# A change to a kernel

A Trainium2 kernel in raw Bass. Each change is traced through the code before it is run; then its result is given, and at the end why.

## The inputs

The reference program's inputs, by name, type and shape:

~~~text
x: float32 [4, 256, 256]
ctx_1024: float32 [4, 256, 128]
L0_attn_weight_qkv: float32 [768, 256]
L0_attn_weight_out: float32 [256, 256]
L0_xattn_in_proj_w: float32 [256, 128]
L0_xattn_conv_w: float32 [256, 4]
L0_xattn_conv_b: float32 [256]
L0_xattn_x_proj_w: float32 [40, 256]
L0_xattn_dt_proj_w: float32 [256, 8]
L0_xattn_dt_proj_b: float32 [256]
L0_xattn_A_log: float32 [256, 16]
L0_xattn_D: float32 [256]
L0_ffn_w_gate: float32 [1024, 256]
L0_ffn_w_up: float32 [1024, 256]
L0_ffn_w_down: float32 [256, 1024]
~~~

## The kernel

This version passes the check below.

~~~python
import concourse.bass as bass
from concourse import mybir
from contextlib import ExitStack
ALU = mybir.AluOpType
ACT = mybir.ActivationFunctionType
AX = mybir.AxisListType
F32 = mybir.dt.float32
BF16 = mybir.dt.bfloat16
P = 128
L, N, E = 4, 256, 256
H, DH = 16, 16
B, S, DM = 4, 256, 128
DI, DS, DC, DR = 256, 16, 4, 8
FI = 1024
T = L * N
NT = T // P
HALF = DI // P
BT = B * S
BANK = 512
ATT_SCALE = DH ** -0.5
LN_EPS = 1e-5
Q_EPS = 1e-5
MAGIC = 1.5 * 2.0 ** 23
MASKED = -1e30
NPAR = DC + 3 + DS
BC = 2 * DS
GROUPS = ((0, 2), (2, 4), (4, 8))
POOL_TILES = 3
PARTS = 3
def build(nc, xt, x, wqkv, wo, ctxt, inp, par, xproj, dtproj, wgate, wup, wdown, out):
    with ExitStack() as ctx:
        def sb(name, shape, dt=F32):
            return ctx.enter_context(nc.sbuf_tensor(name, shape, dt))
        def psum(name, shape, dt=F32):
            return ctx.enter_context(nc.psum_tensor(name, shape, dt))
        def sem(name):
            return ctx.enter_context(nc.semaphore(name))
        ident = sb("ident", [P, P])
        ident_bf = sb("ident_bf", [P, P], BF16)
        ones = sb("ones", [P, P])
        pick = sb("pick", [PARTS * BC, BC])
        sel = sb("sel", [PARTS * BC, BC, P], BF16)
        magic = sb("magic", [P, 1])
        eps = sb("eps", [P, 1])
        mhalf = sb("mhalf", [P, NT])
        spare = sb("spare", [P, 2])
        d_diag = sb("d_diag", [P, P])
        x_sb = sb("x_sb", [P, NT, E])
        xt_sb = sb("xt_sb", [P, 2, T])
        wqkv_sb = sb("wqkv_sb", [P, 2, 3 * E])
        wo_sb = sb("wo_sb", [P, 2, E])
        ctx_sb = sb("ctx_sb", [DM, BT])
        inp_sb = sb("inp_sb", [DM, DI])
        par_sb = sb("par_sb", [P, HALF, NPAR])
        xproj_sb = sb("xproj_sb", [P, HALF, PARTS * BC + DR])
        dtproj_sb = sb("dtproj_sb", [DR, DI])
        wraw = sb("wraw", [P, 3, 2048])
        wq = sb("wq", [P, 3, 2048], BF16)
        qkv = sb("qkv", [P, NT, 3 * E])
        sc = sb("sc", [P, L, L, 2 * H])
        mx = sb("mx", [P, L, 2 * H])
        den = sb("den", [P, L, 2 * H])
        ot_sb = sb("ot_sb", [P, 2, T])
        x1 = sb("x1", [P, NT, E])
        u = sb("u", [P, HALF, BT])
        delta = sb("delta", [P, HALF, BT])
        du = sb("du", [P, HALF, BT])
        a_neg = sb("a_neg", [P, HALF, DS])
        dt_lo = sb("dt_lo", [DR, BT])
        mid = sb("mid", [PARTS * BC, BT], BF16)
        bc3 = sb("bc3", [PARTS * BC, BT], BF16)
        decay = sb("decay", [P, 2, B, S])
        state = sb("state", [P, 2, BT])
        c_rep = sb("c_rep", [P, 2, BT])
        cs = sb("cs", [P, 2, BT])
        y = sb("y", [P, HALF, BT])
        bn = sb("bn", [P, NT, 6])
        mv = sb("mv", [P, NT, 2])
        vv = sb("vv", [P, NT])
        rstd = sb("rstd", [P, NT])
        wsum = sb("wsum", [P, 3])
        wscale = sb("wscale", [P, 3])
        winv = sb("winv", [P, 3])
        xmax = sb("xmax", [P, NT])
        xs = sb("xs", [P, NT])
        xr = sb("xr", [P, NT])
        gscale = sb("gscale", [P, NT])
        uscale = sb("uscale", [P, NT])
        uscale127 = sb("uscale127", [P, NT])
        hmax = sb("hmax", [P, 2])
        hs = sb("hs", [P, NT])
        nmr = sb("nmr", [P, NT])
        hi = sb("hi", [P, 2])
        hr = sb("hr", [P, 2])
        oscale = sb("oscale", [P, NT])
        prod = [a[:].rearrange("p k (l w) -> p (k l) w", l=2) for a in (state, cs)]
        o_sb = y[:].rearrange("p h (l w) -> p (h l) w", l=2)
        rest = ctx_sb[0:PARTS * BC, :]
        conv = delta
        soft = y
        qflat = qkv[:].rearrange("p t w -> p (t w)")
        sz = qflat[:, 0:2048].rearrange("p (t e) -> p t e", e=E)
        xq = qflat[:, 2048:3072].bitcast(BF16).rearrange("p (t e) -> p t e", e=E)
        xqt = qflat[:, 3072:4096].bitcast(BF16).rearrange("p (e t) -> p e t", e=2)
        hq = qflat[:, 4096:5120].bitcast(BF16).rearrange("p (k o) -> p k o", k=2)
        hqt = qflat[:, 5120:6144].bitcast(BF16).rearrange("p (k j t) -> p k j t", k=2, j=8)
        x2 = x_sb
        xqf = ot_sb[:].rearrange("p h t -> p (h t)").rearrange("p (t e) -> p t e", e=E)
        gate = c_rep
        hid = cs
        qf = state
        fin = decay[:].rearrange("p a b s -> p (a b s)").rearrange("p (t e) -> p t e", e=E)
        p_y = psum("p_y", [P, 2 * BANK])
        p_b = [psum("p_b0", [P, 2 * BANK]), psum("p_b1", [P, 2 * BANK])]
        p_c = psum("p_c", [P, 2 * BANK])
        s_inp, s_ctx0, s_ctx1, s_par, s_proj, s_xt, s_wqkv, s_x, s_wo = map(sem, ["s_inp", "s_ctx0", "s_ctx1", "s_par", "s_proj", "s_xt", "s_wqkv", "s_x", "s_wo"])
        s_wraw = [sem(f"s_wraw{i}") for i in range(3)]
        s_out = sem("s_out")
        s_const = sem("s_const")
        s_sel = sem("s_sel")
        s_masked = sem("s_masked")
        s_dve = sem("s_dve")
        s_act = sem("s_act")
        s_pool = sem("s_pool")
        s_xin = sem("s_xin")
        s_conv = sem("s_conv")
        s_u = sem("s_u")
        s_qkv = sem("s_qkv")
        s_qkv_sb = sem("s_qkv_sb")
        s_xdbl = sem("s_xdbl")
        s_dtlo = sem("s_dtlo")
        s_high = sem("s_high")
        s_bc = sem("s_bc")
        s_dt0 = sem("s_dt0")
        s_dt1 = sem("s_dt1")
        s_soft = sem("s_soft")
        s_wabs = sem("s_wabs")
        s_x2 = sem("s_x2")
        s_gscale = sem("s_gscale")
        s_wscale = sem("s_wscale")
        s_ffn = sem("s_ffn")
        s_os = sem("s_os")
        s_bn = sem("s_bn")
        s_wtot = sem("s_wtot")
        s_winv = sem("s_winv")
        s_wround = sem("s_wround")
        s_wclip = sem("s_wclip")
        s_qk33 = sem("s_qk33")
        s_wq = sem("s_wq")
        s_qk = sem("s_qk")
        s_qkr = sem("s_qkr")
        s_sub = sem("s_sub")
        s_exp = sem("s_exp")
        s_prob = sem("s_prob")
        s_pv = sem("s_pv")
        s_abs = sem("s_abs")
        s_pv3 = sem("s_pv3")
        s_tap = sem("s_tap")
        s_relu = sem("s_relu")
        s_rest = sem("s_rest")
        s_du = sem("s_du")
        s_brep, s_crep, s_dbu, s_decay, s_scan, s_csb, s_cs, s_sum = map(
            sem, ["s_brep", "s_crep", "s_dbu", "s_decay", "s_scan", "s_csb", "s_cs", "s_sum"])
        s_zero = sem("s_zero")
        s_y = sem("s_y")
        s_ddiag = sem("s_ddiag")
        s_ot = sem("s_ot")
        s_ot_sb = sem("s_ot_sb")
        s_oproj = sem("s_oproj")
        s_res1 = sem("s_res1")
        s_var = sem("s_var")
        s_rstd = sem("s_rstd")
        s_x1 = sem("s_x1")
        s_sz = sem("s_sz")
        s_yz = sem("s_yz")
        s_yt = sem("s_yt")
        s_xr = sem("s_xr")
        s_xqf = sem("s_xqf")
        s_hs = sem("s_hs")
        s_nmr = sem("s_nmr")
        s_ln2 = sem("s_ln2")
        s_fin_dve = sem("s_fin_dve")
        s_hi = sem("s_hi")
        s_xq0 = sem("s_xq0")
        s_xq1 = sem("s_xq1")
        s_xqtp = sem("s_xqtp")
        s_xqt = sem("s_xqt")
        s_gu, s_gate, s_hid, s_hr, s_qf, s_hq, s_hqtp, s_hqt, s_down, s_res3, s_var3, s_rstd3, s_fin = map(
            sem, ["s_gu", "s_gate", "s_hid", "s_hr", "s_qf", "s_hq", "s_hqtp", "s_hqt", "s_down", "s_res3",
                  "s_var3", "s_rstd3", "s_fin"])
        block = ctx.enter_context(nc.Block())
        def cols(c):
            return slice(c * BANK, (c + 1) * BANK)
        def pv(engine, dst, l, m):
            return engine.tensor_tensor(
                dst.rearrange("p (h q d) -> p h q d", h=2, d=DH),
                qkv[:, 2 * m:2 * m + 2, 2 * E:].rearrange("p h (q d) -> p h q d", d=DH),
                sc[:, l, m, :].rearrange("p (h q) -> p h q", h=2).unsqueeze(3).to_broadcast([P, 2, H, DH]), ALU.mult)
        @block.sync
        def _(sp):
            sp.dma_start(inp_sb[:], inp).then_inc(s_inp, 16)
            for c in range(2):
                sp.dma_start(ctx_sb[:, cols(c)], ctxt[:, cols(c)]).then_inc((s_ctx0, s_ctx1)[c], 16)
            sp.dma_start(par_sb[:], par).then_inc(s_par, 16)
            sp.dma_start(xt_sb[:], xt).then_inc(s_xt, 16)
            sp.dma_start(wqkv_sb[:], wqkv).then_inc(s_wqkv, 16)
            sp.dma_start(xproj_sb[:], xproj).then_inc(s_proj, 16)
            sp.dma_start(dtproj_sb[:], dtproj).then_inc(s_proj, 16)
            for i, w in enumerate((wgate, wup, wdown)):
                sp.dma_start(wraw[:, i, :], w).then_inc(s_wraw[i], 16)
            sp.dma_start(wo_sb[:], wo).then_inc(s_wo, 16)
            sp.dma_start(x_sb[:], x).then_inc(s_x, 16)
            for t in range(NT):
                sp.wait_ge(*((s_fin, t + 1) if t < POOL_TILES else (s_fin_dve, t + 1 - POOL_TILES)))
                sp.dma_start(out[:, t, :], fin[:, t, :]).then_inc(s_out, 16)
            sp.wait_ge(s_out, 16 * NT)
        @block.tensor
        def _(pe):
            pe.wait_ge(s_inp, 16)
            for h in range(HALF):
                for c in range(2):
                    if h == 0:
                        pe.wait_ge((s_ctx0, s_ctx1)[c], 16)
                    mm = pe.matmul((p_y, p_b[0])[h][:, cols(c)], inp_sb[:, h * P:(h + 1) * P], ctx_sb[:, cols(c)],
                                   start=True, stop=True)
                    mm.then_inc(s_xin, 1)
            def qkv_tile(t):
                if t >= 2:
                    pe.wait_ge(s_qkv_sb, t - 1)
                for lo, hi in ((0, BANK), (BANK, 3 * E)):
                    for e in range(2):
                        mm = pe.matmul((p_b[1], p_c)[t % 2][:, lo:hi], xt_sb[:, e, t * P:(t + 1) * P],
                                       wqkv_sb[:, e, lo:hi], start=(e == 0), stop=(e == 1))
                mm.then_inc(s_qkv, 1)
            pe.wait_ge(s_xt, 16)
            pe.wait_ge(s_wqkv, 16)
            for t in range(3):
                qkv_tile(t)
            pe.wait_ge(s_proj, 32)
            pe.wait_ge(s_u, 2)
            for c in range(2):
                for h in range(HALF):
                    mm = pe.matmul(p_b[0][0:PARTS * BC + DR, cols(c)], xproj_sb[:, h, :], u[:, h, cols(c)],
                                   start=(h == 0), stop=(h == 1))
            mm.then_inc(s_xdbl, 1)
            qkv_tile(3)
            pe.wait_ge(s_dtlo, 1)
            for h in range(HALF):
                if h == 1:
                    pe.wait_ge(s_rest, 1)
                for c in range(2):
                    mm = pe.matmul((p_y, p_b[0])[h][:, cols(c)], dtproj_sb[:, h * P:(h + 1) * P], dt_lo[:, cols(c)],
                                   start=True, stop=True)
                mm.then_inc((s_dt0, s_dt1)[h], 1)
            pe.wait_ge(s_const, 4)
            pe.wait_ge(s_wabs, 3)
            pe.wait_ge(s_qkv_sb, 4)
            pe.matmul(p_c[:, 0:3], ones[:], wsum[:], start=True, stop=True).then_inc(s_wtot, 1)
            for t in range(4, NT):
                if t == 5:
                    pe.wait_ge(s_wscale, 1)
                qkv_tile(t)
            def rep(dst, row, c):
                return pe.matmul(dst[:, cols(c)], sel[:, bass.ds(row, 1), :], bc3[:, cols(c)], start=True, stop=True)
            def b_row(i, r, k, c, first=False):
                if not first:
                    pe.wait_ge(s_scan, i * 2 - 3 + c)
                rep(p_b[k], r, c).then_inc(s_brep, 1)
            def c_row(i, r, first=False):
                if not first:
                    pe.wait_ge(s_csb, i)
                rep(p_c, DS + r, 0)
                rep(p_c, DS + r, 1).then_inc(s_crep, 1)
            def d_u(c):
                pe.matmul(p_y[:, cols(c)], d_diag[:], u[:, 0, cols(c)], start=True, stop=False)
            def sum_state(i, k, c, start=False, stop=False):
                pe.wait_ge(s_cs, i * 2 + c + 1)
                pe.matmul(p_y[:, cols(c)], ident[:], cs[:, k, cols(c)], start=start, stop=stop).then_inc(s_sum, 1)
            def turn_o(g):
                pe.wait_ge(s_pv, g + 1)
                if g == 1:
                    pe.wait_ge(s_ot_sb, 1)
                for tt in range(4):
                    for e in range(2):
                        t = g * 4 + tt
                        mm = pe.transpose(p_c[:, e * BANK + tt * P:e * BANK + (tt + 1) * P],
                                          o_sb[:, t // 2, (t % 2) * E + e * P:(t % 2) * E + (e + 1) * P], ident[:])
                mm.then_inc(s_ot, 1)
            def out_proj(g):
                pe.wait_ge(s_ot_sb, g + 1)
                if g == 1:
                    pe.wait_ge(s_res1, 1)
                for tt in range(4):
                    for e in range(2):
                        mm = pe.matmul(p_y[:, tt * E:(tt + 1) * E],
                                       ot_sb[:, e, (g * 4 + tt) * P:(g * 4 + tt + 1) * P], wo_sb[:, e, :],
                                       start=(e == 0), stop=(e == 1))
                mm.then_inc(s_oproj, 1)
            pe.wait_ge(s_qkv_sb, NT)
            pe.wait_ge(s_relu, 2)
            pe.wait_ge(s_sel, 1)
            pe.wait_ge(s_bc, 2)
            pe.wait_ge(s_wo, 16)
            for k in range(2):
                for c in range(2):
                    b_row(k, k, k, c, first=True)
            turn_o(0)
            out_proj(0)
            turn_o(1)
            for c in range(2):
                b_row(2, 2, 0, c)
            pe.wait_ge(s_ot_sb, 2)
            c_row(0, 0, first=True)
            out_proj(1)
            c_row(1, 1)
            for c in range(2):
                b_row(3, 3, 1, c)
            pe.wait_ge(s_res1, 2)
            pe.wait_ge(s_ddiag, 1)
            for c in range(2):
                d_u(c)
            c_row(2, 2)
            for c in range(2):
                sum_state(0, 0, c)
            c_row(3, 3)
            def row(i, r, k, stop=False, start=False):
                for c in range(2):
                    b_row(i, r, k, c)
                    if start:
                        pe.wait_ge(s_y, c + 1)
                    sum_state(i - 3, 1 - k, c, start=start, stop=stop)
                c_row(i, r)
            with pe.Fori(0, (DS - 4) // 2) as pair:
                for k in range(2):
                    row(pair * 2 + 4 + k, pair * 2 + 4 + k, k)
            for r in range(4):
                row(DS + r, r, r % 2, stop=(r == 2), start=(r == 3))
            with pe.Fori(0, (DS - 4) // 2) as pair:
                for k in range(2):
                    row(pair * 2 + DS + 4 + k, pair * 2 + 4 + k, k)
            for i in range(2 * DS - 3, 2 * DS):
                for c in range(2):
                    sum_state(i, i % 2, c, stop=(i == 2 * DS - 1))
            pe.wait_ge(s_scan, 4 * DS)
            for g, (lo, hi) in enumerate(GROUPS):
                pe.wait_ge(s_yz, g + 1)
                for t in range(lo, hi):
                    for h in range(HALF):
                        mm = pe.transpose(p_b[t // 4][:, (t % 4) * E + h * P:(t % 4) * E + (h + 1) * P],
                                          y[:, h, t * P:(t + 1) * P], ident[:])
                mm.then_inc(s_yt, 1)
            def turn_x(g):
                lo, hi = GROUPS[g]
                pe.wait_ge((s_xq0, s_xq0, s_xq1)[g], (1, 2, 1)[g])
                dst = p_c[:, cols(g % 2)].bitcast(BF16)
                for e in range(2):
                    for t in range(lo, hi):
                        mm = pe.transpose(dst[:, (e * (hi - lo) + t - lo) * P:(e * (hi - lo) + t - lo + 1) * P],
                                          xq[:, t, e * P:(e + 1) * P], ident_bf[:])
                mm.then_inc(s_xqtp, 1)
            def gate_up(t, first=False):
                for c in range(2):
                    if not first:
                        pe.wait_ge(s_hid, 2 * t + c - 1)
                    for i, dst in ((0, p_y), (1, p_b[0])):
                        w = wq[:, i, :].rearrange("p (e o) -> p e o", e=2)
                        for e in range(2):
                            mm = pe.matmul(dst[:, cols(c)], xqt[:, e, t * P:(t + 1) * P], w[:, e, cols(c)],
                                           start=(e == 0), stop=(e == 1))
                    mm.then_inc(s_gu, 1)
            wd = wq[:, 2, :].rearrange("p (k o) -> p k o", k=8)
            def turn(t, k):
                pe.wait_ge(s_hq, t + 1)
                dst = p_b[1][:, cols(k)].bitcast(BF16)
                for j in range(8):
                    mm = pe.transpose(dst[:, j * P:(j + 1) * P], hq[:, k, j * P:(j + 1) * P], ident_bf[:])
                mm.then_inc(s_hqtp, 1)
            def down(t, k, first=False):
                pe.wait_ge(s_hqt, t + 1)
                if not first:
                    pe.wait_ge(s_res3, t - 1)
                for j in range(8):
                    mm = pe.matmul(p_c[:, k * BANK:k * BANK + E], hqt[:, k, j, :], wd[:, j, :],
                                   start=(j == 0), stop=(j == 7))
                mm.then_inc(s_down, 1)
            pe.wait_ge(s_csb, 2 * DS)
            turn_x(0)
            pe.wait_ge(s_wq, 3)
            pe.wait_ge(s_x2, 2)
            pe.wait_ge(s_xqt, 1)
            for t in range(NT + 3):
                if t == 2:
                    pe.wait_ge(s_xqt, 2)
                if t < NT:
                    gate_up(t, first=(t == 0))
                if t == 0:
                    turn_x(1)
                if t == 2:
                    pe.wait_ge(s_x2, 3)
                if t == 3:
                    turn_x(2)
                if 2 <= t < NT + 2:
                    turn(t - 2, t % 2)
                if t == 3:
                    pe.wait_ge(s_xqt, 3)
                if t >= 3:
                    down(t - 3, (t - 3) % 2, first=(t < 5))
        @block.scalar
        def _(act):
            n_act = [0]
            def link(ins):
                n_act[0] += 1
                ins.then_inc(s_act, 1)
                act.wait_ge(s_act, n_act[0])
            def qkv_out(t):
                act.wait_ge(s_qkv, t + 1)
                act.activation(qkv[:, t, :], (p_b[1], p_c)[t % 2][:, 0:3 * E], ACT.Copy).then_inc(s_qkv_sb, 1)
            act.wait_ge(s_const, 3)
            act.activation(spare[:, 0:1], mhalf[:, 0:1], ACT.Silu)
            act.wait_ge(s_par, 16)
            for h in range(HALF):
                for c in range(2):
                    act.wait_ge(s_xin, 2 * h + c + 1)
                    act.activation(conv[:, h, cols(c)], (p_y, p_b[0])[h][:, cols(c)], ACT.Identity,
                                   scale=par_sb[:, h, DC - 1:DC], bias=par_sb[:, h, DC:DC + 1]).then_inc(s_tap, 1)
            qkv_out(0)
            for h in range(HALF):
                act.wait_ge(s_conv, (h + 1) * 2 * (DC - 1))
                act.activation(u[:, h, :], conv[:, h, :], ACT.Silu).then_inc(s_u, 1)
            qkv_out(1)
            link(act.activation(a_neg[:], par_sb[:, :, DC + 3:], ACT.Exp))
            qkv_out(2)
            act.wait_ge(s_xdbl, 1)
            act.activation(dt_lo[:], p_b[0][PARTS * BC:PARTS * BC + DR, :], ACT.Copy).then_inc(s_dtlo, 1)
            act.activation(bc3[:], p_b[0][0:PARTS * BC, :], ACT.Copy).then_inc(s_high, 1)
            qkv_out(3)
            for h in range(HALF):
                act.wait_ge((s_dt0, s_dt1)[h], 1)
                act.activation(soft[:, h, :], (p_y, p_b[0])[h][:], ACT.Abs,
                               bias=par_sb[:, h, DC + 1:DC + 2]).then_inc(s_abs, 1)
                act.wait_ge(s_abs, h + 1)
                act.activation(soft[:, h, :], soft[:, h, :], ACT.Exp, scale=-1.0).then_inc(s_act, 1)
                n_act[0] += 1
            act.wait_ge(s_act, n_act[0])
            for h in range(HALF):
                act.activation(soft[:, h, :], soft[:, h, :], ACT.Ln, bias=1.0).then_inc(s_soft, 1)
            link(act.activation(a_neg[:], a_neg[:], ACT.Copy, scale=-1.0))
            qkv_out(4)
            act.wait_ge(s_winv, 1)
            for i in range(3):
                qkv_out(5 + i)
                act.activation(wraw[:, i, :], wraw[:, i, :], ACT.Identity, scale=winv[:, i:i + 1],
                               bias=magic[:]).then_inc(s_wround, 1)
            act.wait_ge(s_sub, 1)
            act.activation(sc[:], sc[:], ACT.Exp, scale=ATT_SCALE).then_inc(s_exp, 1)
            def o_out(g):
                act.wait_ge(s_ot, g + 1)
                act.activation(ot_sb[:, :, g * BANK:(g + 1) * BANK], p_c[:].rearrange("p (e t) -> p e t", e=2),
                               ACT.Copy).then_inc(s_ot_sb, 1)
            def decays(h, i, n, k, first=False):
                if not first:
                    act.wait_ge(s_scan, i * 2 - 2)
                act.activation(decay[:, k, :, 1:S], delta[:, h, :].rearrange("p (b s) -> p b s", b=B)[:, :, 1:S],
                               ACT.Exp, scale=a_neg[:, h, bass.ds(n, 1)]).then_inc(s_decay, 1)
            def c_out(i, k, first=False):
                if not first:
                    act.wait_ge(s_cs, i * 2 - 2)
                act.wait_ge(s_crep, i + 1)
                act.activation(c_rep[:, k, :], p_c[:], ACT.Copy).then_inc(s_csb, 1)
            o_out(0)
            act.wait_ge(s_zero, 1)
            act.wait_ge(s_du, 2)
            decays(0, 0, 0, 0, first=True)
            decays(0, 1, 1, 1, first=True)
            o_out(1)
            for k in range(2):
                c_out(k, k, first=True)
            with act.Fori(0, (DS - 2) // 2) as pair:
                for k in range(2):
                    decays(0, pair * 2 + 2 + k, pair * 2 + 2 + k, k)
                    c_out(pair * 2 + 2 + k, k)
            for k in range(2):
                decays(1, DS + k, k, k)
                c_out(DS + k, k)
            for c in range(2):
                act.wait_ge(s_sum, 2 * DS - 1 + c)
                act.activation(y[:, 0, cols(c)], p_y[:, cols(c)], ACT.Copy).then_inc(s_y, 1)
            with act.Fori(0, (DS - 2) // 2) as pair:
                for k in range(2):
                    decays(1, pair * 2 + DS + 2 + k, pair * 2 + 2 + k, k)
                    c_out(pair * 2 + DS + 2 + k, k)
            act.wait_ge(s_x1, NT)
            for g in range(2):
                act.activation(sz[:, 4 * g:4 * g + 4, :], x1[:, 4 * g:4 * g + 4, :], ACT.Silu).then_inc(s_sz, 1)
            def x_out(g):
                lo, hi = GROUPS[g]
                act.wait_ge(s_xqtp, g + 1)
                act.activation(xqt[:, :, lo * P:hi * P],
                               p_c[:, cols(g % 2)].bitcast(BF16)[:, 0:2 * (hi - lo) * P].rearrange("p (e t) -> p e t", e=2),
                               ACT.Copy).then_inc(s_xqt, 1)
            lo, hi = GROUPS[2]
            def standardised():
                act.wait_ge(s_nmr, 1)
                for t in range(lo, hi):
                    ins = act.activation(x2[:, t, :], x2[:, t, :], ACT.Identity, scale=rstd[:, t:t + 1],
                                         bias=nmr[:, t:t + 1])
                ins.then_inc(s_ln2, 1)
            def rounded():
                act.wait_ge(s_xr, 3)
                for t in range(lo, hi):
                    ins = act.activation(xqf[:, t, :], x2[:, t, :], ACT.Identity, scale=xr[:, t:t + 1], bias=magic[:])
                ins.then_inc(s_xqf, 1)
            x_out(0)
            def gates(t, k, first=False):
                if not first:
                    act.wait_ge(s_hid, 2 * t - 2)
                for c in range(2):
                    act.wait_ge(s_gu, 2 * t + c + 1)
                    act.activation(gate[:, k, cols(c)], p_y[:, cols(c)], ACT.Silu,
                                   scale=gscale[:, t:t + 1]).then_inc(s_gate, 1)
            def scaled(t, k, first=False):
                act.wait_ge(s_hr, t + 1)
                if not first:
                    act.wait_ge(s_hq, t - 1)
                act.activation(qf[:, k, :], hid[:, k, :], ACT.Identity, scale=hr[:, k:k + 1],
                               bias=magic[:]).then_inc(s_qf, 1)
            def turned(t, k, first=False):
                act.wait_ge(s_hqtp, t + 1)
                if not first:
                    act.wait_ge(s_down, t - 1)
                act.activation(hqt[:, k, :, :].rearrange("p j t -> p (j t)"), p_b[1][:, cols(k)].bitcast(BF16),
                               ACT.Copy).then_inc(s_hqt, 1)
            for t in range(NT + 2):
                if t < NT:
                    if t in (0, 2, 4):
                        act.wait_ge(s_gscale, t // 2 + 1)
                    gates(t, t % 2, first=(t < 2))
                if t == 0:
                    x_out(1)
                    standardised()
                if t == 3:
                    x_out(2)
                if 1 <= t < NT + 1:
                    scaled(t - 1, (t - 1) % 2, first=(t < 3))
                if t == 1:
                    rounded()
                if t >= 2:
                    turned(t - 2, t % 2, first=(t < 4))
        @block.gpsimd
        def _(pool):
            n_pool = [0]
            def link(ins):
                n_pool[0] += 1
                ins.then_inc(s_pool, 1)
                pool.wait_ge(s_pool, n_pool[0])
            pool.memset(ones[:], 1.0).then_inc(s_const, 1)
            pool.memset(magic[:], MAGIC).then_inc(s_const, 1)
            pool.memset(mhalf[:], -0.5).then_inc(s_const, 1)
            link(pool.memset(pick[:], 0.0))
            for q in range(PARTS):
                link(pool.affine_select(out=pick[:], in_=pick[:], compare_op=ALU.not_equal, fill=1.0, base=-q * BC,
                                        pattern=[[-1, BC]], channel_multiplier=1))
            pool.wait_ge(s_const, 3)
            link(pool.affine_select(out=ident[:], in_=ones[:], compare_op=ALU.is_equal, fill=0.0, base=0,
                                    pattern=[[-1, P]], channel_multiplier=1))
            pool.tensor_copy(ident_bf[:], ident[:]).then_inc(s_const, 1)
            pool.memset(eps[:], LN_EPS)
            pool.memset(decay[:], 0.0).then_inc(s_zero, 1)
            qs = qkv[:].rearrange("p (l h) w -> p l h w", l=L)
            for l in range(L):
                keys = l + 1 if l < L - 1 else 2
                pool.wait_ge(s_qkv_sb, 2 * l + 2)
                if l >= 2:
                    pool.wait_ge(s_qkr, l - 1)
                pool.tensor_tensor(prod[l % 2][:, 0:keys, :].rearrange("p m (h e) -> p m h e", h=2),
                                   qs[:, 0:keys, :, E:2 * E],
                                   qs[:, l:l + 1, :, 0:E].to_broadcast([P, keys, 2, E]), ALU.mult).then_inc(s_qk, 1)
            def ternary(i):
                pool.wait_ge(s_wclip, i + 1)
                pool.tensor_scalar(wq[:, i, :], wraw[:, i, :], -MAGIC, 1.0, ALU.add, ALU.mult).then_inc(s_wq, 1)
            ternary(0)
            ternary(1)
            pool.wait_ge(s_prob, 1)
            for m in range(L - 1):
                dst = o_sb[:, L - 1, :] if m == 0 else prod[1][:, m, :]
                ins = pv(pool, dst, L - 1, m)
            link(ins)
            for m in range(1, L - 1):
                ins = pool.tensor_tensor(o_sb[:, L - 1, :], o_sb[:, L - 1, :], prod[1][:, m, :], ALU.add)
                if m == 1:
                    link(ins)
            ins.then_inc(s_pv3, 1)
            ternary(2)
            def times_c(i, k, first=False):
                pool.wait_ge(s_csb, i + 1)
                for c in range(2):
                    if not first:
                        pool.wait_ge(s_sum, i * 2 - 3 + c)
                    pool.wait_ge(s_scan, i * 2 + c + 1)
                    pool.tensor_tensor(cs[:, k, cols(c)], state[:, k, cols(c)], c_rep[:, k, cols(c)],
                                       ALU.mult).then_inc(s_cs, 1)
            for k in range(2):
                times_c(k, k, first=True)
            pool.wait_ge(s_var, 2)
            pool.tensor_tensor(rstd[:], vv[:], mhalf[:], ALU.pow).then_inc(s_rstd, 1)
            with pool.Fori(0, DS - 1) as pair:
                for k in range(2):
                    times_c(pair * 2 + 2 + k, k)
            for g, (lo, hi) in enumerate(GROUPS):
                pool.wait_ge(s_var, g + 3)
                pool.tensor_tensor(rstd[:, lo:hi], vv[:, lo:hi], mhalf[:, 0:hi - lo], ALU.pow).then_inc(s_rstd, 1)
            def ints(t, k, first=False):
                pool.wait_ge(s_qf, t + 1)
                if not first:
                    pool.wait_ge(s_hqtp, t - 1)
                pool.tensor_scalar(hq[:, k, :], qf[:, k, :], -MAGIC, 1.0, ALU.add, ALU.mult).then_inc(s_hq, 1)
            def out_scale(t):
                pool.wait_ge(s_hs, t + 1)
                pool.tensor_tensor(oscale[:, t:t + 1], hs[:, t:t + 1], wscale[:, 2:3], ALU.mult).then_inc(s_os, 1)
            def normalise(t):
                pool.wait_ge(s_bn, 2 * t + 2)
                link(pool.tensor_tensor(vv[:, t:t + 1], mv[:, t, 1:2], eps[:], ALU.add))
                pool.tensor_tensor(rstd[:, t:t + 1], vv[:, t:t + 1], mhalf[:, 0:1], ALU.pow).then_inc(s_rstd3, 1)
                if t >= POOL_TILES:
                    return
                pool.wait_ge(s_rstd3, t + 1)
                pool.tensor_scalar(fin[:, t, :], fin[:, t, :], mv[:, t, 0:1], rstd[:, t:t + 1], ALU.subtract,
                                   ALU.mult).then_inc(s_fin, 1)
            for t in range(NT + 3):
                if t < NT:
                    out_scale(t)
                    ints(t, t % 2, first=(t < 2))
                if t == 0:
                    pool.wait_ge(s_xqf, 1)
                    pool.tensor_scalar(xq[:, 4:, :], xqf[:, 4:, :], -MAGIC, 1.0, ALU.add, ALU.mult).then_inc(s_xq1, 1)
                if t >= 3:
                    normalise(t - 3)
        @block.vector
        def _(dve):
            n_dve = [0]
            def link(ins):
                n_dve[0] += 1
                ins.then_inc(s_dve, 1)
                dve.wait_ge(s_dve, n_dve[0])
            dve.memset(sc[:], MASKED).then_inc(s_masked, 1)
            dve.wait_ge(s_pool, 4)
            dve.tensor_copy(sel[:], pick[:].unsqueeze(2).to_broadcast([PARTS * BC, BC, P])).then_inc(s_sel, 1)
            done = {}
            for h, c, j in ([(0, c, j) for c in range(2) for j in range(1, DC)] +
                            [(1, c, j) for j in range(1, DC) for c in range(2)]):
                if j == 1:
                    dve.wait_ge(s_tap, 2 * h + c + 1)
                else:
                    dve.wait_ge(s_conv, done[h, c, j - 1])
                xin = (p_y, p_b[0])[h][:, cols(c)].rearrange("p (b s) -> p b s", b=2)
                acc = conv[:, h, cols(c)].rearrange("p (b s) -> p b s", b=2)
                dve.scalar_tensor_tensor(acc[:, :, j:], xin[:, :, 0:S - j], par_sb[:, h, DC - 1 - j:DC - j],
                                         acc[:, :, j:], ALU.mult, ALU.add).then_inc(s_conv, 1)
                done[h, c, j] = len(done) + 1
            dve.wait_ge(s_const, 4)
            dve.tensor_scalar(d_diag[:], ident[:], par_sb[:, 0, DC + 2:DC + 3], None, ALU.mult).then_inc(s_ddiag, 1)
            for i in range(3):
                dve.wait_ge(s_wraw[i], 16)
                dve.tensor_reduce(wsum[:, i:i + 1], wraw[:, i, :], AX.X, ALU.add,
                                  apply_absolute_value=True).then_inc(s_wabs, 1)
            dve.wait_ge(s_high, 1)
            dve.tensor_tensor(rest, p_b[0][0:PARTS * BC, :], bc3[:], ALU.subtract).then_inc(s_rest, 1)
            dve.wait_ge(s_rest, 1)
            link(dve.tensor_copy(mid[:], rest))
            dve.tensor_tensor(bc3[2 * BC:, :], rest[2 * BC:, :], mid[2 * BC:, :], ALU.subtract).then_inc(s_bc, 1)
            dve.tensor_copy(bc3[BC:2 * BC, :], mid[BC:2 * BC, :]).then_inc(s_bc, 1)
            def score(l):
                dve.wait_ge(s_qk, l + 1)
                dve.tensor_reduce(sc[:, l, 0:l + 1, :], prod[l % 2][:, 0:l + 1, :].rearrange("p m (h d) -> p m h d", d=DH),
                                  AX.X, ALU.add).then_inc(s_qkr, 1)
            dve.wait_ge(s_masked, 1)
            score(0)
            for h in range(HALF):
                dve.wait_ge(s_abs, h + 1)
                dve.tensor_scalar(delta[:, h, :], (p_y, p_b[0])[h][:], par_sb[:, h, DC + 1:DC + 2], 0.0,
                                  ALU.add, ALU.max).then_inc(s_relu, 1)
                if h == 0:
                    score(1)
            dve.wait_ge(s_wtot, 1)
            dve.tensor_scalar(wscale[:], p_c[:, 0:3], 1.0 / (FI * E), Q_EPS, ALU.mult, ALU.add).then_inc(s_wscale, 1)
            dve.wait_ge(s_wscale, 1)
            dve.reciprocal(winv[:], wscale[:]).then_inc(s_winv, 1)
            def clip(i):
                dve.wait_ge(s_wround, i + 1)
                dve.tensor_scalar(wraw[:, i, :], wraw[:, i, :], MAGIC - 1.0, MAGIC + 1.0, ALU.max,
                                  ALU.min).then_inc(s_wclip, 1)
            for h in range(HALF):
                dve.wait_ge(s_soft, h + 1)
                link(dve.tensor_tensor(delta[:, h, :], delta[:, h, :], soft[:, h, :], ALU.add))
                dve.tensor_tensor(du[:, h, :], delta[:, h, :], u[:, h, :], ALU.mult).then_inc(s_du, 1)
            clip(0)
            score(2)
            dve.wait_ge(s_qkv_sb, NT)
            query, keys = (qkv[:, :, e * E:(e + 1) * E].rearrange("p (l h) w -> p l h w", l=L) for e in range(2))
            dve.tensor_tensor(prod[1][:, 2:, :].rearrange("p m (h e) -> p m h e", h=2), keys[:, 2:],
                              query[:, L - 1:].to_broadcast([P, 2, 2, E]), ALU.mult).then_inc(s_qk33, 1)
            clip(1)
            dve.wait_ge(s_qk33, 1)
            score(3)
            dve.wait_ge(s_qkr, 4)
            scv = sc[:].rearrange("p l m g -> p l g m")
            link(dve.tensor_reduce(mx[:], scv, AX.X, ALU.max))
            dve.tensor_tensor(sc[:], sc[:], mx[:].unsqueeze(2).to_broadcast([P, L, L, 2 * H]),
                              ALU.subtract).then_inc(s_sub, 1)
            clip(2)
            dve.wait_ge(s_exp, 1)
            link(dve.tensor_reduce(den[:], scv, AX.X, ALU.add))
            link(dve.reciprocal(den[:], den[:]))
            dve.tensor_tensor(sc[:], sc[:], den[:].unsqueeze(2).to_broadcast([P, L, L, 2 * H]),
                              ALU.mult).then_inc(s_prob, 1)
            dve.wait_ge(s_prob, 1)
            pv(dve, o_sb[:, 0, :], 0, 0)
            pv(dve, o_sb[:, 1, :], 1, 0)
            link(pv(dve, prod[0][:, 0, :], 1, 1))
            dve.tensor_tensor(o_sb[:, 1, :], o_sb[:, 1, :], prod[0][:, 0, :], ALU.add).then_inc(s_pv, 1)
            pv(dve, o_sb[:, 2, :], 2, 0)
            pv(dve, prod[0][:, 1, :], 2, 1)
            link(pv(dve, prod[0][:, 2, :], 2, 2))
            link(dve.tensor_tensor(prod[0][:, 1, :], prod[0][:, 1, :], prod[0][:, 2, :], ALU.add))
            dve.tensor_tensor(o_sb[:, 2, :], o_sb[:, 2, :], prod[0][:, 1, :], ALU.add)
            link(pv(dve, prod[0][:, 3, :], 3, 3))
            dve.wait_ge(s_pv3, 1)
            dve.tensor_tensor(o_sb[:, 3, :], o_sb[:, 3, :], prod[0][:, 3, :], ALU.add).then_inc(s_pv, 1)
            def inject(h, i, k, c):
                dve.wait_ge(s_brep, i * 2 + c + 1)
                dve.tensor_tensor(p_b[k][:, cols(c)], du[:, h, cols(c)], p_b[k][:, cols(c)],
                                  ALU.mult).then_inc(s_dbu, 1)
            def scan(i, k, following, first=False):
                dve.wait_ge(s_decay, i + 1)
                dec = decay[:, k, :, :].rearrange("p b s -> p (b s)")
                for c in range(2):
                    if following is not None:
                        inject(following, i + 1, 1 - k, c)
                    dve.wait_ge(s_dbu, i * 2 + c + 1)
                    if not first:
                        dve.wait_ge(s_cs, i * 2 - 3 + c)
                    dve.tensor_tensor_scan(state[:, k, cols(c)], dec[:, cols(c)], p_b[k][:, cols(c)], 0.0,
                                           ALU.mult, ALU.add).then_inc(s_scan, 1)
            def stats(a, lo, n):
                for t in range(lo, lo + n):
                    ins = dve.bn_stats(bn[:, t, :], a[:, t, :])
                link(ins)
                for t in range(lo, lo + n):
                    ins = dve.bn_aggr(mv[:, t, :], bn[:, t, :])
                link(ins)
                dve.tensor_scalar(vv[:, lo:lo + n], mv[:, lo:lo + n, 1], LN_EPS, None, ALU.add).then_inc(s_var, 1)
            def standardise(a, lo, n):
                for t in range(lo, lo + n):
                    ins = dve.tensor_scalar(a[:, t, :], a[:, t, :], mv[:, t, 0:1], rstd[:, t:t + 1],
                                            ALU.subtract, ALU.mult)
                return ins
            def residual1(g):
                dve.wait_ge(s_oproj, g + 1)
                dve.tensor_tensor(x1[:, g * 4:(g + 1) * 4, :], x_sb[:, g * 4:(g + 1) * 4, :],
                                  p_y[:].rearrange("p (t e) -> p t e", e=E), ALU.add).then_inc(s_res1, 1)
                dve.wait_ge(s_res1, g + 1)
                stats(x1, 4 * g, 4)
            for c in range(2):
                inject(0, 0, 0, c)
            scan(0, 0, 0, first=True)
            dve.wait_ge(s_x, 16)
            residual1(0)
            scan(1, 1, 0, first=True)
            residual1(1)
            with dve.Fori(0, (DS - 4) // 2) as pair:
                for k in range(2):
                    scan(pair * 2 + 2 + k, k, 0)
            scan(DS - 2, 0, 0)
            scan(DS - 1, 1, 1)
            dve.wait_ge(s_rstd, 1)
            with dve.Fori(0, (DS - 2) // 2) as pair:
                for k in range(2):
                    scan(pair * 2 + DS + k, k, 1)
                dve.tensor_scalar(x1[:, bass.ds(pair, 1), :], x1[:, bass.ds(pair, 1), :], mv[:, bass.ds(pair, 1), 0:1],
                                  rstd[:, bass.ds(pair, 1)], ALU.subtract, ALU.mult).then_inc(s_x1, 1)
            standardise(x1, NT - 1, 1).then_inc(s_x1, 1)
            scan(2 * DS - 2, 0, 1)
            scan(2 * DS - 1, 1, None)
            dve.wait_ge(s_y, 2)
            yv = y[:].rearrange("p h (b s) -> p h b s", b=B)
            szv = sz.rearrange("p (b h) s -> p h b s", h=2)
            for g in range(2):
                two = slice(2 * g, 2 * g + 2)
                dve.wait_ge(s_sz, g + 1)
                dve.tensor_tensor(yv[:, 0, two], yv[:, 0, two], szv[:, 0, two], ALU.mult)
            def gated(g):
                lo, hi = GROUPS[g]
                some = slice(lo // 2, hi // 2)
                dve.wait_ge(s_sum, 4 * DS - (1, 1, 0)[g])
                link(dve.scalar_tensor_tensor(y[:, 1, lo * P:hi * P], u[:, 1, lo * P:hi * P],
                                              par_sb[:, 1, DC + 2:DC + 3], p_y[:, lo * P:hi * P], ALU.mult, ALU.add))
                dve.tensor_tensor(yv[:, 1, some], yv[:, 1, some], szv[:, 1, some], ALU.mult).then_inc(s_yz, 1)
            def residual2(g):
                lo, hi = GROUPS[g]
                dve.wait_ge(s_yt, g + 1)
                dve.tensor_tensor(x2[:, lo:hi, :], x1[:, lo:hi, :],
                                  p_b[lo // 4][:, (lo % 4) * E:(lo % 4 + hi - lo) * E].rearrange("p (t e) -> p t e", e=E),
                                  ALU.add).then_inc(s_x2, 1)
            def norm(g):
                lo, hi = GROUPS[g]
                dve.wait_ge(s_rstd, g + 2)
                link(standardise(x2, lo, hi - lo))
            def token_scales(g):
                lo, hi = GROUPS[g]
                link(dve.tensor_reduce(xmax[:, lo:hi], x2[:, lo:hi, :], AX.X, ALU.max, apply_absolute_value=True))
                link(dve.tensor_scalar(xs[:, lo:hi], xmax[:, lo:hi], 1.0 / 127.0, Q_EPS, ALU.mult, ALU.add))
                dve.reciprocal(xr[:, lo:hi], xs[:, lo:hi]).then_inc(s_xr, 1)
            def quantise(g):
                lo, hi = GROUPS[g]
                dve.wait_ge(s_xr, g + 1)
                for t in range(lo, hi):
                    ins = dve.tensor_scalar(xqf[:, t, :], x2[:, t, :], xr[:, t:t + 1], MAGIC, ALU.mult, ALU.add)
                link(ins)
                dve.tensor_scalar(xq[:, lo:hi, :], xqf[:, lo:hi, :], MAGIC, None, ALU.subtract).then_inc(s_xq0, 1)
            def ffn_scales(g):
                lo, hi = GROUPS[g]
                dve.tensor_scalar(gscale[:, lo:hi], xs[:, lo:hi], wscale[:, 0:1], None, ALU.mult).then_inc(s_gscale, 1)
                link(dve.tensor_scalar(uscale[:, lo:hi], xs[:, lo:hi], wscale[:, 1:2], None, ALU.mult))
                link(dve.tensor_scalar(uscale127[:, lo:hi], uscale[:, lo:hi], 1.0 / 127.0, None, ALU.mult))
            gated(0)
            gated(1)
            residual2(0)
            dve.wait_ge(s_x2, 1)
            stats(x2, 0, 2)
            residual2(1)
            norm(0)
            token_scales(0)
            quantise(0)
            ffn_scales(0)
            stats(x2, 2, 2)
            gated(2)
            norm(1)
            token_scales(1)
            quantise(1)
            ffn_scales(1)
            residual2(2)
            dve.wait_ge(s_x2, 3)
            stats(x2, 4, 4)
            dve.wait_ge(s_rstd, 4)
            dve.scalar_tensor_tensor(nmr[:, 4:], mv[:, 4:, 0], -1.0, rstd[:, 4:], ALU.mult, ALU.mult).then_inc(s_nmr, 1)
            def products(t, k, first=False):
                if not first:
                    dve.wait_ge(s_qf, t - 1)
                for c in range(2):
                    dve.wait_ge(s_gate, 2 * t + c + 1)
                    dve.tensor_tensor(hid[:, k, cols(c)], gate[:, k, cols(c)], p_b[0][:, cols(c)],
                                      ALU.mult).then_inc(s_hid, 1)
                dve.wait_ge(s_hid, 2 * t + 2)
                dve.tensor_reduce(hmax[:, k:k + 1], hid[:, k, :], AX.X, ALU.max,
                                  apply_absolute_value=True).then_inc(s_ffn, 1)
            def scale(t, k):
                dve.wait_ge(s_ffn, t + 1)
                dve.tensor_scalar(hs[:, t:t + 1], hmax[:, k:k + 1], uscale127[:, t:t + 1], Q_EPS, ALU.mult,
                                  ALU.add).then_inc(s_hs, 1)
            def inverse(t, k):
                dve.wait_ge(s_hs, t + 1)
                dve.reciprocal(hi[:, k:k + 1], hs[:, t:t + 1]).then_inc(s_hi, 1)
            def up_inverse(t, k):
                dve.wait_ge(s_hi, t + 1)
                dve.tensor_tensor(hr[:, k:k + 1], uscale[:, t:t + 1], hi[:, k:k + 1], ALU.mult).then_inc(s_hr, 1)
            def residual(t):
                dve.wait_ge(s_down, t + 1)
                dve.wait_ge(s_os, t + 1)
                dve.scalar_tensor_tensor(fin[:, t, :], p_c[:, (t % 2) * BANK:(t % 2) * BANK + E], oscale[:, t:t + 1],
                                         x2[:, t, :], ALU.mult, ALU.add).then_inc(s_res3, 1)
            def sums(t):
                dve.wait_ge(s_res3, t + 1)
                dve.bn_stats(bn[:, t, :], fin[:, t, :]).then_inc(s_bn, 1)
            def moments(t):
                dve.wait_ge(s_bn, 2 * t + 1)
                dve.bn_aggr(mv[:, t, :], bn[:, t, :]).then_inc(s_bn, 1)
            def normalise(t):
                dve.wait_ge(s_rstd3, t + 1)
                dve.tensor_scalar(fin[:, t, :], fin[:, t, :], mv[:, t, 0:1], rstd[:, t:t + 1], ALU.subtract,
                                  ALU.mult).then_inc(s_fin_dve, 1)
            for t in range(NT + 3):
                k, r = t % 2, t - 3
                if t < NT:
                    products(t, k, first=(t < 2))
                if t == 1:
                    dve.wait_ge(s_ln2, 1)
                    token_scales(2)
                    ffn_scales(2)
                if 0 <= r and t != NT - 1:
                    residual(r)
                if t < NT:
                    scale(t, k)
                if 0 <= r and t != NT - 1:
                    sums(r)
                if t < NT:
                    inverse(t, k)
                if 0 <= r and t != NT - 1:
                    moments(r)
                if t < NT:
                    up_inverse(t, k)
                if t == NT - 1:
                    residual(r)
                    sums(r)
                    moments(r)
                if t >= NT - 1:
                    normalise(r - 1)
            normalise(NT - 1)
def kernel(x, ctx_1024, L0_attn_weight_qkv, L0_attn_weight_out, L0_xattn_in_proj_w, L0_xattn_conv_w,
           L0_xattn_conv_b, L0_xattn_x_proj_w, L0_xattn_dt_proj_w, L0_xattn_dt_proj_b, L0_xattn_A_log,
           L0_xattn_D, L0_ffn_w_gate, L0_ffn_w_up, L0_ffn_w_down):
    import numpy as np
    import concourse.bacc as bacc
    from concourse.bass_utils import run_bass_kernel_spmd
    def rows(w, n):
        return np.ascontiguousarray(np.asarray(w).reshape(n, P, -1).transpose(1, 0, 2))
    x = np.asarray(x)
    flat = x.reshape(T, E)
    par = np.concatenate([np.asarray(L0_xattn_conv_w), np.asarray(L0_xattn_conv_b)[:, None],
                          np.asarray(L0_xattn_dt_proj_b)[:, None], np.asarray(L0_xattn_D)[:, None],
                          np.asarray(L0_xattn_A_log)], axis=1)
    xp = np.asarray(L0_xattn_x_proj_w).T
    arrays = {
        "xt": rows(flat.T, 2),
        "x": rows(flat, NT),
        "wqkv": rows(np.asarray(L0_attn_weight_qkv).T, 2),
        "wo": rows(np.asarray(L0_attn_weight_out).T, 2),
        "ctxt": np.ascontiguousarray(np.asarray(ctx_1024).reshape(BT, DM).T),
        "inp": np.ascontiguousarray(np.asarray(L0_xattn_in_proj_w).T),
        "par": rows(par, HALF),
        "xproj": rows(np.concatenate([xp[:, DR:]] * PARTS + [xp[:, :DR]], axis=1), HALF),
        "dtproj": np.ascontiguousarray(np.asarray(L0_xattn_dt_proj_w).T),
        "wgate": rows(np.asarray(L0_ffn_w_gate).T, 2).reshape(P, -1),
        "wup": rows(np.asarray(L0_ffn_w_up).T, 2).reshape(P, -1),
        "wdown": rows(np.asarray(L0_ffn_w_down).T, 8).reshape(P, -1),
    }
    nc = bacc.Bacc("TRN2", target_bir_lowering=False, num_devices=1)
    args = [nc.dram_tensor(name, a.shape, mybir.dt.from_np(a.dtype), kind="ExternalInput").ap()
            for name, a in arrays.items()]
    out = nc.dram_tensor("out", (P, NT, E), F32, kind="ExternalOutput").ap()
    build(nc, *args, out)
    r = run_bass_kernel_spmd(nc, [arrays], core_ids=[0])
    return r.results[0]["out"].transpose(1, 0, 2).reshape(L, N, E)
~~~

## The check

Each version is built for the chip and then run in the instruction-level simulator with its race detector on. The run must end, and the outputs must be finite and agree with the reference within bounds. A version can fail by a data race, a semaphore race, a deadlock, NaN or inf, wrong values, a read of memory that it has not written, or a refusal by the build. The simulator fills memory that was never written with NaN and refuses most reads of bytes that still belong to an earlier tile.

## Change 1, to the kernel above

~~~diff
--- before.py
+++ after.py
@@ -342,17 +342,20 @@
                 for c in range(2):
                     sum_state(i, i % 2, c, stop=(i == 2 * DS - 1))
             pe.wait_ge(s_scan, 4 * DS)
-            for g, (lo, hi) in enumerate(GROUPS):
+            def turn_y(g):
+                lo, hi = GROUPS[g]
                 pe.wait_ge(s_yz, g + 1)
                 for t in range(lo, hi):
                     for h in range(HALF):
                         mm = pe.transpose(p_b[t // 4][:, (t % 4) * E + h * P:(t % 4) * E + (h + 1) * P],
                                           y[:, h, t * P:(t + 1) * P], ident[:])
                 mm.then_inc(s_yt, 1)
+            turn_y(0)
+            turn_y(1)
             def turn_x(g):
                 lo, hi = GROUPS[g]
                 pe.wait_ge((s_xq0, s_xq0, s_xq1)[g], (1, 2, 1)[g])
-                dst = p_c[:, cols(g % 2)].bitcast(BF16)
+                dst = p_c[:, cols(g // 2)].bitcast(BF16)
                 for e in range(2):
                     for t in range(lo, hi):
                         mm = pe.transpose(dst[:, (e * (hi - lo) + t - lo) * P:(e * (hi - lo) + t - lo + 1) * P],
@@ -386,23 +389,24 @@
             pe.wait_ge(s_csb, 2 * DS)
             turn_x(0)
             pe.wait_ge(s_wq, 3)
+            pe.wait_ge(s_yz, 3)
             pe.wait_ge(s_x2, 2)
             pe.wait_ge(s_xqt, 1)
             for t in range(NT + 3):
-                if t == 2:
-                    pe.wait_ge(s_xqt, 2)
+                if t in (2, 4):
+                    pe.wait_ge(s_xqt, t // 2 + 1)
                 if t < NT:
                     gate_up(t, first=(t == 0))
+                if t == 0:
+                    turn_y(2)
                 if t == 0:
                     turn_x(1)
                 if t == 2:
                     pe.wait_ge(s_x2, 3)
-                if t == 3:
-                    turn_x(2)
                 if 2 <= t < NT + 2:
                     turn(t - 2, t % 2)
                 if t == 3:
-                    pe.wait_ge(s_xqt, 3)
+                    turn_x(2)
                 if t >= 3:
                     down(t - 3, (t - 3) % 2, first=(t < 5))
         @block.scalar
@@ -496,7 +500,7 @@
                 lo, hi = GROUPS[g]
                 act.wait_ge(s_xqtp, g + 1)
                 act.activation(xqt[:, :, lo * P:hi * P],
-                               p_c[:, cols(g % 2)].bitcast(BF16)[:, 0:2 * (hi - lo) * P].rearrange("p (e t) -> p e t", e=2),
+                               p_c[:, cols(g // 2)].bitcast(BF16)[:, 0:2 * (hi - lo) * P].rearrange("p (e t) -> p e t", e=2),
                                ACT.Copy).then_inc(s_xqt, 1)
             lo, hi = GROUPS[2]
             def standardised():
@@ -537,12 +541,13 @@
                     gates(t, t % 2, first=(t < 2))
                 if t == 0:
                     x_out(1)
-                    standardised()
                 if t == 3:
                     x_out(2)
                 if 1 <= t < NT + 1:
                     scaled(t - 1, (t - 1) % 2, first=(t < 3))
                 if t == 1:
+                    standardised()
+                if t == 2:
                     rounded()
                 if t >= 2:
                     turned(t - 2, t % 2, first=(t < 4))
@@ -831,18 +836,13 @@
             norm(0)
             token_scales(0)
             quantise(0)
+            gated(2)
             ffn_scales(0)
             stats(x2, 2, 2)
-            gated(2)
             norm(1)
             token_scales(1)
             quantise(1)
             ffn_scales(1)
-            residual2(2)
-            dve.wait_ge(s_x2, 3)
-            stats(x2, 4, 4)
-            dve.wait_ge(s_rstd, 4)
-            dve.scalar_tensor_tensor(nmr[:, 4:], mv[:, 4:, 0], -1.0, rstd[:, 4:], ALU.mult, ALU.mult).then_inc(s_nmr, 1)
             def products(t, k, first=False):
                 if not first:
                     dve.wait_ge(s_qf, t - 1)
@@ -882,10 +882,6 @@
                 k, r = t % 2, t - 3
                 if t < NT:
                     products(t, k, first=(t < 2))
-                if t == 1:
-                    dve.wait_ge(s_ln2, 1)
-                    token_scales(2)
-                    ffn_scales(2)
                 if 0 <= r and t != NT - 1:
                     residual(r)
                 if t < NT:
@@ -898,6 +894,17 @@
                     moments(r)
                 if t < NT:
                     up_inverse(t, k)
+                if t == 0:
+                    residual2(2)
+                    dve.wait_ge(s_x2, 3)
+                    stats(x2, 4, 4)
+                    dve.wait_ge(s_rstd, 4)
+                    dve.scalar_tensor_tensor(nmr[:, 4:], mv[:, 4:, 0], -1.0, rstd[:, 4:], ALU.mult,
+                                             ALU.mult).then_inc(s_nmr, 1)
+                if t == 1:
+                    dve.wait_ge(s_ln2, 1)
+                    token_scales(2)
+                    ffn_scales(2)
                 if t == NT - 1:
                     residual(r)
                     sums(r)
~~~

### Trace

1. The diff, in order.
 - PE: the loop over GROUPS becomes `turn_y(g)`. Calls 0 and 1 stay in place, and `turn_y(2)` (p_b[1], s_yz, s_yt) moves behind `gate_up(0)`.
 - PE `turn_x`: the p_c bank goes from `g % 2` to `g // 2`, so 0, 0, 1.
 - PE: new `wait_ge(s_yz, 3)` before the loop. The wait for s_xqt 3 moves from late t=3 to the start of t=4. `turn_x(2)` now follows `turn(1,1)`.
 - ACT: `x_out` takes the same bank index. `standardised` moves from t=0 to t=1, and `rounded` from t=1 to t=2.
 - DVE: `gated(2)` moves ahead of `ffn_scales(0)`. `residual2(2)`, its stats and nmr move to the end of t=0. The s_ln2 block moves to the end of t=1.

2. `turn_y(2)` waits for s_yz 3 and writes tiles 4..7, all in p_b[1]. Earlier readers of p_b[1] are the scans, closed by `pe.wait_ge(s_scan, 4 * DS)`. Between that wait and the call, `gate_up(0)` writes only p_y and p_b[0]. The next writer is `turn(0,0)` at t=2, behind `pe.wait_ge(s_x2, 3)`, which the read in `residual2(2)` raises. The bank is exclusive throughout. The transposes read y, which no FFN buffer aliases: gate is c_rep, hid is cs, qf is state, fin is decay.

3. Can `gate_up(0)` overwrite p_y before `gated(2)` reads it? `gated(2)` reads p_y columns 512..1023, and `gate_up` writes both banks. The read is linked, then the multiply raises s_yz to 3. The new `pe.wait_ge(s_yz, 3)` stands before the loop, so this is ordered. `gated(0)` and `gated(1)` are counts 1 and 2. p_b[0] is guarded by s_x2 2, reached by `residual2(0)` and `residual2(1)`.

4. p_c bank 0: `turn_x(0)` follows s_csb 32, the last copy out of c_rep's source. `turn_x(1)` now writes the same bank. ACT's `x_out(0)` must have finished reading, and `pe.wait_ge(s_xqt, 1)` before the loop gives that. `x_out(1)` reads bank 0 after s_xqtp 2. The next writer is `down(0,0)` at t=3, after the s_xqt 2 wait at the start of t=2. Closed.

5. p_c bank 1: `turn_x(2)` writes 2*4*128 = 1024 bf16, 2048 bytes, exactly one bank. Earlier readers ended at s_csb 32. `down(0,0)` may run while ACT reads bank 1 in `x_out(2)`, but it writes bank 0. `down(1,1)` at t=4 writes bank 1, and t=4 begins with `pe.wait_ge(s_xqt, 4 // 2 + 1)` = 3. `down(2,0)` waits for s_res3 1 as before. The Trainium skill's PSUM page makes bank by quadrant the unit of collision. No two engines meet on one here.

6. xqt contents: `gate_up(0)` and `gate_up(1)` use tiles 0 and 1 (s_xqt 1). `gate_up(2)` and `gate_up(3)` use group 1 (s_xqt 2 at t=2). `gate_up(4)` uses group 2 and comes after the s_xqt 3 wait at t=4. With `turn_x(2)` now in bank 1, the removed late t=3 wait has no client left at t=3, by step 5.

7. Deadlock, first trip. DVE ends the prologue with `ffn_scales(1)`, so s_gscale is 2, s_xq0 is 2 and s_yz is 3. PE runs `gate_up(0)` (s_gu 2), `turn_y(2)` (s_yt 3) and `turn_x(1)` (s_xqtp 2). ACT runs `gates(0)`, then `x_out(1)`. DVE runs `products(0)` up to s_hr 1, then `residual2(2)` on s_yt 3, then stats to s_var 5. Pool stands at `pool.wait_ge(s_var, g + 3)` = 5 ahead of `out_scale(0)`. Does DVE need `out_scale(0)` or `ints(0)` before s_var 5? `products(0)` and `products(1)` skip the s_qf wait, and scale, inverse and up_inverse wait on DVE's own semaphores. Pool therefore gets s_var 5 and raises s_rstd 4, and DVE makes s_nmr 1.

8. Second and third trips. PE `gate_up(1)` needs s_hid 1 and 2. ACT: `gates(1)`, `scaled(0)` (s_hr 1), `standardised` (s_nmr 1). DVE: `products(1)`, s_hr 2, then s_ln2, raising s_xr and s_gscale to 3. At t=2 PE has s_xqt 2 and s_hid 3, 4, and runs `gate_up(2)` before `turn(0,0)`. ACT: `gates(2)` needs s_hid 2 and s_gu 6, `scaled(1)` needs s_hr 2, `rounded` needs s_xr 3. None needs Pool's later work. Pool, after `ints(0)`, waits at s_xqf 1; PE's `turn(0,0)` needs only s_hq 1. ACT's `turned(0)` follows on s_hqtp 1.

9. Trip t=3. PE: `gate_up(3)`, then `turn(1,1)` on s_hq 2. Pool gets s_xqf, writes xq[:,4:], and runs `ints(1)` on s_qf 2 from ACT's t=2. Then `turn_x(2)` runs on s_xq1 1 and `down(0)` on s_hqt 1. ACT: `gates(3)`, `x_out(2)` on s_xqtp 3, `scaled(2)` on s_hr 3, which DVE made in t=2, then `turned(1)` on s_hqtp 2. DVE's `products(3)` needs s_qf 2, and its `residual(0)` needs s_down 1 and s_os 1. No cycle closes. At t=4 ACT's s_gscale 3 is long reached. From t=5 to t=10 the order is the old one.

10. SBUF data of group 2. Stats reads x2 tiles 4..7 after s_x2 3 and links. ACT overwrites them only after s_nmr, which follows those links and s_rstd 4. `token_scales(2)` reads after s_ln2. `rounded` reads xr after s_xr 3. `residual(4)` at DVE t=8 (t=7 is residual 4 in the last branch, r=4) reads x2 long after s_ln2. `scale(4)` reads uscale127 linked at t=1. Could Pool's `normalise(4)` rewrite rstd[:,4] under ACT? It follows s_bn, whose DVE chain starts after s_ln2.

11. Correction to step 10: r = t - 3, so `residual(4)` is in t=7, the last branch. The ordering stands.

12. DVE neighbours. `gated(2)` after `quantise(0)` shares no bytes with xq or xqf. `ffn_scales(0)` reads xs, linked in `token_scales(0)`. `residual2(2)` after `up_inverse(0)` is disjoint from hr. Stats at t=0 waits on s_x2 3 before reading.

13. Names and counts: the PE block no longer binds lo and hi at its own level, and every remaining use there binds its own. Each semaphore still has one incrementing engine in the same order: s_var 1..5, s_rstd 1..4, s_xr 1..3, s_yt 1..3. Links stay outside Fori loops.

14. Forecast: a pass. The riskiest new access is `turn_x(1)` writing p_c bank 0, where `x_out(0)` reads, and `pe.wait_ge(s_xqt, 1)` closes it. Next is `gate_up(0)` over p_y, closed by the new wait for s_yz 3.

Verdict before the run: it passes the check (chance of passing: 93 in 100).

### Result

The version passed the check.

## Why change 1 passed

A near version failed with a data race:

~~~text
PsumBankConflict: PSUM bank conflict (core 0): DVE READ(p_y) and the earlier PE WRITE(p_y) both use PSUM bank 1, partitions 0-31, and nothing orders them: the earlier instruction is PE instruction #289 and engine DVE is only synchronized with PE instructions through #279.
Prior Instruction I-488 :  PE Matmult out=[dt.float32@p_y_set+512:[[1024, 128], [1, 512]]] in=[dt.bfloat16@wq_set+1536:[[6144, 128], [1, 512]], dt.bfloat16@qkv_set+7168:[[12288, 128], [1, 128]]] start_tensor_calc=False stop_tensor_calc=True tile_size=(128, 128) tile_position=(0, 0) 
[cut]
~~~

From that version to this one (the hunks that bear on the fault; 5 others are left out):

~~~diff
--- before.py
+++ after.py
@@ -390,22 +390,22 @@
             turn_x(0)
             pe.wait_ge(s_wq, 3)
+            pe.wait_ge(s_yz, 3)
             pe.wait_ge(s_x2, 2)
             pe.wait_ge(s_xqt, 1)
             for t in range(NT + 3):
-                if t == 2:
-                    pe.wait_ge(s_xqt, 2)
+                if t in (2, 4):
+                    pe.wait_ge(s_xqt, t // 2 + 1)
                 if t < NT:
                     gate_up(t, first=(t == 0))
                 if t == 0:
                     turn_y(2)
+                if t == 0:
                     turn_x(1)
                 if t == 2:
                     pe.wait_ge(s_x2, 3)
-                if t == 3:
-                    turn_x(2)
                 if 2 <= t < NT + 2:
                     turn(t - 2, t % 2)
                 if t == 3:
-                    pe.wait_ge(s_xqt, 3)
+                    turn_x(2)
                 if t >= 3:
                     down(t - 3, (t - 3) % 2, first=(t < 5))
@@ -836,16 +837,11 @@
             token_scales(0)
             quantise(0)
+            gated(2)
             ffn_scales(0)
             stats(x2, 2, 2)
-            gated(2)
             norm(1)
             token_scales(1)
             quantise(1)
             ffn_scales(1)
-            residual2(2)
-            dve.wait_ge(s_x2, 3)
-            stats(x2, 4, 4)
-            dve.wait_ge(s_rstd, 4)
-            dve.scalar_tensor_tensor(nmr[:, 4:], mv[:, 4:, 0], -1.0, rstd[:, 4:], ALU.mult, ALU.mult).then_inc(s_nmr, 1)
             def products(t, k, first=False):
                 if not first:
~~~

The rule is in the message: a DVE read and a PE write of one PSUM bank need an order between them. The PSUM page also makes bank by quadrant the unit of collision.

The change moves `turn_y(2)` behind `gate_up(0)`. Before the change, the wait for s_yz 3 inside the `GROUPS` loop stood ahead of every `gate_up`, so `gated(2)` had finished reading p_y. After the move, that wait comes too late for `gate_up(0)`, which writes both banks of p_y. The new `pe.wait_ge(s_yz, 3)` before the loop restores the order. `gated(2)` reads `p_y[:, lo * P:hi * P]`, columns 512 to 1023. Its `link` completes that read before the multiply raises s_yz to 3.

The near version lacks this wait. Its s_x2 2 comes from `residual2(1)`, which precedes `gated(2)`. The blamed PE write has output `p_y_set+512`, weights at 1536 and activations at 7168. That is `gate_up(0)` with c=1, i=0, e=1. The DVE reader is not named but is likely `gated(2)`. The earlier call of `gated(2)` lets PE pass the wait sooner, but does not create the order. A chip run is not run.

The trace in hindsight. The forecast was right. Step 3 decided it: it asked whether `gate_up(0)` overwrites p_y under `gated(2)` and closed it with the new wait, the pair the near run most likely reports.

Step 10's "DVE t=8" is false: r = t - 3, so `residual(4)` runs at t=7. Step 11 corrects this, and the order against s_ln2 holds either way.

Recounted and sound: `turn_x(2)` fills 2048 bytes, s_var reaches 5 and s_rstd 4 before `out_scale(0)`, and `down(1, 1)` follows s_xqt 3. The pass settles, in the simulator only, the deadlock questions of steps 7 to 9 and the bank order of steps 4 and 5. No step rested on a left-out line.

To carry over. When a block holding a semaphore wait moves later on its queue, list what now runs ahead of it and check that each write to a shared PSUM bank still follows the last read by another engine.
